# A change to a kernel

A Trainium2 kernel in raw Bass. Each change is traced through the code before it is run; then its result is given, and at the end why.

## The inputs

From the reference program:

~~~python
kernel_name = 'mk_xattn_ffn_d4_seqx_r8_f9d2dc'
~~~

The reference program's inputs, by name, type and shape:

~~~text
x: float32 [16, 128, 256]
ctx_2048: float32 [16, 128, 256]
fside_S2_0: float32 [128]
mask_SxS2_bc0: bool [128, 128]
mask_BxS2_bk0: bool [16, 128]
L0_xattn_Wq: float32 [256, 256]
L0_xattn_bq: float32 [256]
L0_xattn_Wk: float32 [64, 256]
L0_xattn_bk: float32 [64]
L0_xattn_Wv: float32 [64, 256]
L0_xattn_bv: float32 [64]
L0_xattn_Wo: float32 [256, 256]
L0_xattn_bo: float32 [256]
L0_ffn_w_gate: float32 [1024, 256]
L0_ffn_w_up: float32 [1024, 256]
L0_ffn_w_down: float32 [256, 1024]
L1_xattn_k: float32 [16, 256]
L1_ffn_w_norm: float32 [256]
L1_ffn_w_router: float32 [256, 32]
L1_ffn_w_gate: float32 [32, 256, 176]
L1_ffn_w_up: float32 [32, 256, 176]
L1_ffn_w_down: float32 [32, 176, 256]
L1_ffn_sw_gate: float32 [256, 704]
L1_ffn_sw_up: float32 [256, 704]
L1_ffn_sw_down: float32 [704, 256]
L1_ffn_w_shared_gate: float32 [256, 1]
L2_xattn_Wq: float32 [256, 256]
L2_xattn_Wk: float32 [64, 256]
L2_xattn_Wv: float32 [64, 256]
L2_xattn_Wfc: float32 [256, 256]
L2_xattn_bfc: float32 [256]
L2_ffn_Wr: float32 [16, 256]
L2_ffn_bias: float32 [16]
L2_ffn_Wg: float32 [16, 256, 128]
L2_ffn_Wu: float32 [16, 256, 128]
L2_ffn_Wd: float32 [16, 128, 256]
L2_ffn_sWg: float32 [256, 128]
L2_ffn_sWu: float32 [256, 128]
L2_ffn_sWd: float32 [128, 256]
L3_ffn_gate_kernel: float32 [256, 8]
L3_ffn_wi_0: float32 [8, 256, 256]
L3_ffn_wi_1: float32 [8, 256, 256]
L3_ffn_wo: float32 [8, 256, 256]
~~~

## The kernel

This version passes the check below. Parts that the changes do not touch are left out, as marked.

~~~python
import itertools
from contextlib import ExitStack, contextmanager
import numpy as np
import concourse.bass as bass
from concourse import mybir
P = 128
B = 16
T = B * P
D = 256
KC = D // P
H, HD = 32, 8
G = 8
# ... lines 13 to 63 left out
def after(t, n):
    return not isinstance(t, int) or t >= n
def ahead(t, n, total=B):
    return not isinstance(t, int) or t + n < total
EPS_Q = float(np.float32(1e-5))
FF = 1024
# ... lines 70 to 75 left out
RING = 4
X_PART = 2
EXPERTS = {"l2f": (16, 128), "l3f": (8, 256)}
class Core:
    def __init__(self, nc, ctx, dram):
# ... lines 81 to 103 left out
        self.identb = self.sb("identb", [P, P], BF16)
# ... lines 105 to 130 left out
    def ps(self, name, shape, dt=F32, ctx=None):
# ... lines 132 to 147 left out
    def xt(self, b):
        return self.x[:, bass.ds(b * D, D)]
def keep_busy(pe, core, out, n):
    for _ in range(n):
        pe.matmul(out[:, 0:W4].rearrange("p (r k) -> p r k", r=4), core.identb[:, :],
                  core.identb[:, :].unsqueeze(1).broadcast_to([P, 4, P]), start=True, stop=True)
def row_stats(dve, core, b):
    dve.bn_stats(core.six[:, bass.ds(b, 1), :].rearrange("p a s -> p (a s)"), core.xt(b))
# ... lines 156 to 166 left out
def normalise(dve, core, out, b):
    return dve.tensor_scalar(out, core.xt(b), core.stats[:, bass.ds(b, 1), 0], core.rstd[:, bass.ds(b, 1)],
# ... lines 169 to 173 left out
def load_inputs(core):
    nc, dram = core.nc, core.dram
    with core.stage() as st:
        const = core.sem("load_const", st)
        band = core.sb("load_band", [P, 4, R], F32, st)
        ps_kv = core.ps("load_ps_kv", [P, W4], F32, st)
# ... lines 180 to 202 left out
        def _(act):
            act.wait_ge(s["kv_put"], 1)
            act.activation(a["kvT0"][:, :], ps_kv[:, 0:P], ACT.Identity, bias=a["bias_kv"][:, :]).then_inc(s["kv_done"], 1)
        @block.gpsimd
        def _(pool):
            pool.memset(core.minus_half[:, :], -0.5).then_inc(const, 1)
            pool.memset(core.ident[:, :], 0.0).then_inc(const, 1)
            pool.memset(core.identb[:, :], 0.0).then_inc(const, 1)
            pool.wait_ge(const, 3)
            for m in (core.ident, core.identb):
# ... lines 213 to 237 left out
def load_ahead(core, sp, b):
    if b < 3:
        for half in range(2):
            sp.dma_start(core.ffn_raw[b][:, half * FF:half * FF + FF],
                         core.dram[("l0f_wg", "l0f_wu", "l0f_wd")[b]][:, half * FF:half * FF + FF]).then_inc(core.ffn_in[b], 16)
# ... lines 243 to 251 left out
def hold_experts(core, name, ctx):
    E, FE = EXPERTS[name]
    FCH = min(FE, P)
    core.experts[name] = (core.sb(f"{name}_w_gu_all", [P, E * KC * 2 * FE], F32, ctx),
                          core.sb(f"{name}_w_d_all", [FCH, E * (FE // FCH) * D], F32, ctx))
def load_experts(core, sp, name):
    w_gu_all, w_d_all = core.experts[name]
    E = EXPERTS[name][0]
    for buf, key in ((w_gu_all, "w_gu"), (w_d_all, "w_d")):
        sp.dma_start(buf[:, :].rearrange("p (e n) -> p e n", e=E), core.dram[f"{name}_{key}"]
                     .rearrange("e p c n -> p e (c n)")).then_inc(core.experts_in[name], 16)
V_STEP = P + 16
def gqa_attention(core, name, w, masked):
    nc, dram = core.nc, core.dram
    with core.stage() as st:
# ... lines 267 to 298 left out
        ps_s = [core.ps(f"{name}_ps_s{s}", [P, W4], F32, st) for s in range(4)]
        ps_t = [core.ps(f"{name}_ps_t{s}", [P, W4], F32, st) for s in range(2)]
        ps_o = core.ps(f"{name}_ps_o", [P, W4], F32, st)
        ps_io = core.ps(f"{name}_ps_io", [P, W4], F32, st)
# ... lines 303 to 330 left out
        def _(sp):
            def load_ctx(b, u):
                sp.dma_start(ctxT[u][:, :, :], dram["ctxT"][bass.ds(b, 1)].rearrange("a p c t -> p (a c) t"))\
                  .then_inc(ctx_in[u], 16)
            def keep_k(b, u):
                sp.wait_ge(kv_done, b + 1)
                sp.dma_start(core.k_rows[bass.ds(b, 1)].rearrange("a g t -> (a g) t"), kvT[u][G * HD:P, :])\
                  .then_inc(k_out, 16)
            def load_k(b, u):
# ... lines 340 to 342 left out
                for c in range(KC):
                    rows = core.k_rows[bass.ds(b, 1), c * 32:c * 32 + 32, :].rearrange("a g t -> (a g) t")
                    sp.dma_start(kT[u][:, c, :], rows.unsqueeze(1).broadcast_to([32, R, P])).then_inc(k_in[u], 16)
            def turn(b, u):
                keep_k(b, u)
                if ahead(b, 2):
# ... lines 349 to 377 left out
        def _(pool):
# ... lines 379 to 387 left out
            def spread(b, u):
                if after(b, 2):
                    pool.wait_ge(s_put, b * G - G)
                if masked:
                    pool.tensor_tensor(mask[u][:, :], pair_neg[:, :], pad_neg[:, bass.ds(b * P, P)], ALU.add)\
# ... lines 393 to 424 left out
        def _(dve):
            def sum_weights(n, half):
                dve.wait_ge(core.ffn_in[n], 16 * (half + 1))
                dve.tensor_reduce(core.w_sum[:, 2 * n + half:2 * n + half + 1], core.ffn_raw[n][:, half * FF:half * FF + FF],
# ... lines 429 to 481 left out
            def batch(b, u):
                if ahead(b, 2):
# ... lines 484 to 492 left out
                if masked and isinstance(b, int) and b == 0:
# ... lines 494 to 499 left out
                if masked and isinstance(b, int) and 2 <= b <= 4:
# ... lines 501 to 512 left out
                if masked and isinstance(b, int) and b == 0:
# ... lines 514 to 518 left out
                if masked and isinstance(b, int):
# ... lines 520 to 549 left out
        def _(act):
# ... lines 551 to 558 left out
            def copy_kv(b, u):
# ... lines 560 to 563 left out
                if masked:
                    act.activation(kvT[u][:, :], ps_io[:, D:D + P], ACT.Identity, bias=bias_kv[:, :]).then_inc(kv_done, 1)
                else:
                    act.activation(kvT[u][:, :], ps_io[:, D:D + P], ACT.Copy).then_inc(kv_done, 1)
            def copy_q(b, u):
# ... lines 569 to 571 left out
                for c in range(KC):
                    src = ps_io[:, D + c * P:D + c * P + P]
                    if masked:
                        act.activation(qT[u][:, c, :], src, ACT.Identity, bias=bias_q[:, c:c + 1]).then_inc(q_done, 1)
# ... lines 576 to 583 left out
            def exps(b, c):
                for j in range(4):
# ... lines 586 to 589 left out
                    for r in range(R):
                        last = act.activation(prob[4 * c + j][:, r * P:r * P + P], ps_s[j][:, r * P:r * P + P], ACT.Exp,
                                              bias=neg_max[:, j, r:r + 1])
# ... lines 593 to 605 left out
            def batch(b, u):
                exps(b, 0)
                if ahead(b, 1):
# ... lines 609 to 615 left out
                if ahead(b, 2):
# ... lines 617 to 631 left out
        def _(pe):
# ... lines 633 to 650 left out
            def turn_v(b, u):
                pe.wait_ge(kv_done, min(b + 2, B) if isinstance(b, int) else b + 2)
# ... lines 653 to 662 left out
            def masks(b, c, u, j):
# ... lines 664 to 669 left out
                pe.matmul(ps_s[j][:, :].rearrange("p (r k) -> p r k", r=R), core.identb[:, :],
# ... lines 671 to 710 left out
            def turn_attn(b, u):
                pe.wait_ge(attn_done, b + 1)
                if ahead(b, 2):
# ... lines 714 to 719 left out
            def project_out(b):
# ... lines 721 to 723 left out
                pe.wait_ge(kv_done, min(b + 5, B) if isinstance(b, int) else b + 5)
# ... lines 725 to 727 left out
            def batch(b, u):
# ... lines 729 to 738 left out
                if ahead(b, 1):
# ... lines 740 to 753 left out
                if ahead(b, 1):
                    masks(b + 1, 0, 1 - u, 0)
                if ahead(b, 2):
# ... lines 757 to 759 left out
                if ahead(b, 1):
# ... lines 761 to 763 left out
                if ahead(b, 1):
# ... lines 765 to 767 left out
                if ahead(b, 1):
# ... lines 769 to 792 left out
def channel_attention(core, name):
    nc, dram = core.nc, core.dram
    CH, CD = 8, 16
    with core.stage() as st:
# ... lines 797 to 815 left out
        ps_s = [core.ps(f"{name}_ps_s{s}", [P, W4], F32, st) for s in range(4)]
        ps_t = [core.ps(f"{name}_ps_t{s}", [P, W4], F32, st) for s in range(2)]
        ps_o = core.ps(f"{name}_ps_o", [P, D], F32, st)
        ps_out = core.ps(f"{name}_ps_out", [P, D], F32, st)
# ... lines 820 to 828 left out
        def _(sp):
            def load_ctx(b, u):
                sp.dma_start(ctxT[u][:, :, :], dram["ctxT"][bass.ds(b, 1)].rearrange("a p c t -> p (a c) t"))\
                  .then_inc(ctx_in[u], 16)
                sp.dma_start(ctx[u][:, :], dram["ctx"][bass.ds(b, 1)].rearrange("a p d -> p (a d)"))\
# ... lines 834 to 843 left out
        def _(pool):
# ... lines 845 to 851 left out
            def gather(t):
                for k in range(K):
                    pool.indirect_dma_start(
                        out=got[t % RING][:, k, :], out_offset=None, in_=core.results[0:core.carried_rows, :],
                        in_offset=bass.IndirectOffsetOnAxis(ap=from_slot[:, t, k:k + 1], axis=0))\
# ... lines 857 to 900 left out
        def _(dve):
# ... lines 902 to 906 left out
            def keep_stats(t):
                dve.tensor_tensor(core.stats[:, bass.ds(t, 1), :].rearrange("p a s -> p (a s)"), mean_var[:, :],
# ... lines 909 to 948 left out
            def batch(b, u):
                look = after(b, READY - 2) and ahead(b, 2)
# ... lines 951 to 976 left out
        def _(act):
# ... lines 978 to 983 left out
            def exps(b, c, j):
# ... lines 985 to 988 left out
                for m in range(2):
                    last = act.activation(prob[4 * c + j][:, m * D:m * D + D], ps_s[j][:, m * D:m * D + D], ACT.Exp,
                                          bias=neg_max[:, j, m:m + 1])
# ... lines 992 to 1002 left out
            def batch(b, u):
                for c in range(2):
# ... lines 1005 to 1015 left out
                    if c == 1 and ahead(b, 1):
# ... lines 1017 to 1105 left out
def hadamard_ffn(core, name):
    nc, dram = core.nc, core.dram
    with core.stage() as st:
# ... lines 1109 to 1116 left out
        magic, clip_at, top_level = (sb(n, [P, 1]) for n in ("magic", "clip_at", "top_level"))
# ... lines 1118 to 1120 left out
        xq = sb("xq", [P, D], BF16)
        xqT = [sb(f"xqT{u}", [P, KC, P], BF16) for u in range(2)]
        a_max, a_rec = ([sb(f"{n}{u}", [P, 1]) for u in range(2)] for n in ("a_max", "a_rec"))
        deq = [sb(f"deq{u}", [P, 2]) for u in range(2)]
        b_max, b_rec = sb("b_max", [P, 1]), sb("b_rec", [P, 1])
        b_deq = [sb(f"b_deq{u}", [P, 1]) for u in range(2)]
        gate = sb("gate", [P, FF])
        prod = [sb(f"prod{u}", [P, FF]) for u in range(2)]
        fly = sb("fly", [P, FF])
        mixed = [sb(f"mixed{u}", [P, FF]) for u in range(2)]
        mixedT = sb("mixedT", [P, FF])
        hq = sb("hq", [P, FF], BF16)
        hqT = sb("hqT", [P, FF], BF16)
        ps_g = core.ps(f"{name}_ps_g", [P, FF], F32, st)
        ps_u = core.ps(f"{name}_ps_u", [P, FF], F32, st)
        ps_t = core.ps(f"{name}_ps_t", [P, W4], F32, st)
# ... lines 1137 to 1143 stand in the diff
         hqT_put, hqT_done, y_put, x_done) = (sem(n) for n in (
             "const_done", "xq_done", "deq_done", "xqT_put",
             "xqT_done", "gate_put", "up_put", "silu_done", "prod_done", "mixed_done", "mixT_put", "mixT_done",
             "had_put", "b_scale", "round_done", "hq_done", "hqT_put", "hqT_done", "y_put", "x_done"))
        rstd_done, shift_done, normed, x_scaled, x_rounded = (sem(n) for n in (
            "rstd_done", "shift_done", "normed", "x_scaled", "x_rounded"))
        zeroed = sem("zeroed")
        block = st.enter_context(nc.Block())
        @block.sync
        def _(sp):
            sp.wait_ge(zeroed, 1)
            sp.dma_start(core.results[:, :].rearrange("(n p) d -> p n d", p=P),
                         core.zeros[:, :].unsqueeze(1).broadcast_to([P, 4 * B + 1, D])).then_inc(core.cleared, 16)
        @block.gpsimd
        def _(pool):
            rstd_in_parts(pool, core, rstd_done)
            pool.memset(core.zeros[:, :], 0.0).then_inc(zeroed, 1)
            for n, value in ((magic, MAGIC), (clip_at, MAGIC + 127.0), (top_level, 127.0)):
                pool.memset(n[:, :], value).then_inc(const_done, 1)
# ... lines 1163 to 1169 stand in the diff
                        pool.drain()
                    pool.tensor_tensor(o[:, :, 0, :], v[:, :, 0, :], v[:, :, 1, :], ALU.add)
                    last = pool.tensor_tensor(o[:, :, 1, :], v[:, :, 0, :], v[:, :, 1, :], ALU.subtract)
                last.then_inc(mixed_done, 1)
            over_tiles(pool, butterflies)
        @block.vector
        def _(dve):
            def shifts(lo, hi):
                dve.scalar_tensor_tensor(out=shift[:, lo:hi], in0=core.stats[:, lo:hi, 0], scalar=-1.0, in1=core.rstd[:, lo:hi],
                                         op0=ALU.mult, op1=ALU.mult).then_inc(shift_done, 1)
            def measure_x(t, u):
                dve.wait_ge(normed, t + 1)
                dve.tensor_reduce(a_max[u][:, :], xn[u][:, :], AX.X, ALU.max, apply_absolute_value=True)
# ... lines 1183 to 1191 left out
            def gate_times_up(t, u):
                dve.wait_ge(silu_done, t + 1)
# ... lines 1194 to 1198 left out
            def scale_h(t, u):
                dve.wait_ge(had_put, t + 1)
                dve.tensor_reduce(b_max[:, :], ps_f[:, :], AX.X, ALU.max, apply_absolute_value=True)
                dve.drain()
                dve.tensor_scalar(b_max[:, :], b_max[:, :], 32 * EPS_Q, 1.0 / 128, ALU.max, ALU.mult)
                dve.drain()
                dve.tensor_scalar(b_deq[u][:, :], b_max[:, :], w_mean[:, 2:3], 1.0 / 32, ALU.mult, ALU.mult)
                dve.reciprocal(b_rec[:, :], b_max[:, :]).then_inc(b_scale, 1)
            def quantise_h(t):
                dve.wait_ge(round_done, t + 1)
                if after(t, 1):
                    dve.wait_ge(hqT_put, 2 * t)
                dve.tensor_scalar(hq[:, :], ps_f[:, :], MAGIC, 127.0, ALU.subtract, ALU.min).then_inc(hq_done, 1)
            def add_to_x(t, u):
                dve.wait_ge(y_put, t + 1)
                dve.scalar_tensor_tensor(out=core.xt(t), in0=ps_y, scalar=b_deq[u][:, :], in1=core.xt(t),
                                         op0=ALU.mult, op1=ALU.add).then_inc(x_done, 1)
                dve.drain()
                row_stats(dve, core, t)
# ... lines 1218 to 1226 stand in the diff
            dve.wait_ge(rstd_done, 1)
            shifts(0, FIRST)
            measure_x(0, 0)
            dve.wait_ge(rstd_done, 2)
            shifts(FIRST, B)
            measure_x(1, 1)
            gate_times_up(0, 0)
            measure_x(2, 0)
            gate_times_up(1, 1)
            measure_x(3, 1)
            over_x_pipe(dve, tile)
            finish_rows(dve, core, 0, B - 1)
# ... lines 1239 to 1241 left out
        def _(act):
            def norm(t, u):
                act.activation(xn[u][:, :], core.xt(t), ACT.Identity, bias=shift[:, bass.ds(t, 1)],
                               scale=core.rstd[:, bass.ds(t, 1)]).then_inc(normed, 1)
            def round_x(t, u):
                act.wait_ge(x_scaled, t + 1)
                if after(t, 1):
                    act.wait_ge(xq_done, t)
                act.activation(xr[:, :], xn[u][:, :], ACT.Identity, bias=magic[:, :], scale=a_rec[u][:, :])\
                    .then_inc(x_rounded, 1)
            def clip_x(t):
                act.wait_ge(x_rounded, t + 1)
                if after(t, 1):
                    act.wait_ge(xqT_put, t)
                act.activation(xq[:, :], xr[:, :], ACT.Relu, bias=clip_at[:, :], scale=-1.0).then_inc(xq_done, 1)
            def copy_xqT(t, u):
# ... lines 1258 to 1264 stand in the diff
                act.wait_ge(deq_done, 2 * t + 2)
                if after(t, 1):
                    act.wait_ge(prod_done, t)
                act.activation(gate[:, :], ps_g[:, :], ACT.Silu, scale=deq[u][:, 0:1]).then_inc(silu_done, 1)
            def copy_mixedT(t, half):
                act.wait_ge(mixT_put, 2 * t + half + 1)
                if after(t, 1) and half == 0:
                    act.wait_ge(had_put, t)
                act.activation(mixedT[:, half * W4:half * W4 + W4], ps_t[:, :], ACT.Copy).then_inc(mixT_done, 1)
            def round_h(t):
                act.wait_ge(b_scale, t + 1)
                act.activation(ps_f[:, :], ps_f[:, :], ACT.Identity, bias=magic[:, :], scale=b_rec[:, :])\
                    .then_inc(round_done, 1)
            def copy_hqT(t, half):
                act.wait_ge(hqT_put, 2 * t + half + 1)
                if after(t, 1) and half == 0:
                    act.wait_ge(y_put, t)
                act.activation(hqT[:, half * W4:half * W4 + W4], ps_hqT, ACT.Copy).then_inc(hqT_done, 1)
# ... lines 1283 to 1302 stand in the diff
            act.wait_ge(const_done, 3)
            round_x(0, 0)
            clip_x(0)
            round_x(1, 1)
            copy_xqT(0, 0)
            clip_x(1)
            norm(2, 0)
            copy_xqT(1, 1)
            silu(0, 0)
            round_x(2, 0)
            clip_x(2)
            act.wait_ge(shift_done, 2)
            norm(3, 1)
# ... lines 1316 to 1323 stand in the diff
        @block.tensor
        def _(pe):
            def turn_xq(t, u):
                pe.wait_ge(xq_done, t + 1)
# ... lines 1328 to 1336 stand in the diff
                    pe.wait_ge(xqT_done, t + 1)
                for ps, w, free, put in ((ps_g, gate_w, silu_done, gate_put), (ps_u, up_w, prod_done, up_put))[which:which + 1]:
                    if after(t, 1):
                        pe.wait_ge(free, t)
                    for h in range(2):
                        for c in range(KC):
                            last = pe.matmul(ps[:, h * W4:h * W4 + W4], xqT[u][:, c, :], w[:, c, h * W4:h * W4 + W4],
                                             start=(c == 0), stop=(c == KC - 1))
                    last.then_inc(put, 1)
            def turn_mixed(t, u, half):
                if half == 0:
                    pe.wait_ge(mixed_done, t + 1)
                if half or after(t, 1):
                    pe.wait_ge(mixT_done, 2 * t + half)
                for c in range(half * NF // 2, (half + 1) * NF // 2):
                    at = (c % (NF // 2)) * P
                    last = pe.transpose(ps_t[:, at:at + P], mixed[u][:, c * P:c * P + P], core.ident[:, :])
                last.then_inc(mixT_put, 1)
            def transform(t, half):
                if half == 0:
                    pe.wait_ge(mixT_done, 2 * t + 2)
                    if after(t, 1):
                        pe.wait_ge(hq_done, t)
                for c in range(half * NF // 2, (half + 1) * NF // 2):
                    last = pe.matmul(ps_f[:, c * P:c * P + P], mixedT[:, c * P:c * P + P], had[:, :], start=True, stop=True)
                if half:
                    last.then_inc(had_put, 1)
            def turn_hq(t, half):
                if half == 0:
# ... lines 1366 to 1373 stand in the diff
                    at = half * W4 + c * P
                    last = pe.transpose(ps_hqT[:, c * P:c * P + P], hq[:, at:at + P], core.identb[:, :])
# ... lines 1376 to 1397 stand in the diff
            turn_xq(0, 0)
            turn_xq(1, 1)
            gate_up(0, 0, 0)
            gate_up(0, 0, 1)
# ... lines 1402 to 1407 stand in the diff
            down(B - 1)
def gated_long_conv(core, name):
    nc, dram = core.nc, core.dram
    NH, N8 = 16, 8
    COLS = B * N8 * N8
    with core.stage() as st:
        def sb(n, shape, dt=F32, c=st):
            return core.sb(f"{name}_{n}", shape, dt, c)
        def sem(n):
            return core.sem(f"{name}_{n}", st)
        ctxT, taps = core.ctxT, core.taps
        vT = sb("vT", [P, KC, B, P])
# ... lines 1420 to 1426 left out
        with ExitStack() as ph:
# ... lines 1428 to 1432 left out
            ps = [core.ps(f"{name}_ps_x{u}", [P, W4], F32, ph) for u in range(2)]
            ps_sum = [core.ps(f"{name}_ps_sum{u}", [P, W4], F32, ph) for u in range(2)]
            block = ph.enter_context(nc.Block())
            @block.sync
            def _(sp):
                def load(b, r):
                    if after(b, RING):
                        sp.wait_ge(weighed, b - (RING - 1))
                    sp.dma_start(ctx[r][:, :], dram["ctx"][bass.ds(b, 1)].rearrange("a p d -> p (a d)"))\
                      .then_inc(ctx_in[r], 16)
                over_ring(sp, load, B, RING)
# ... lines 1444 to 1451 left out
            def _(dve):
# ... lines 1453 to 1473 left out
                def tile(b, r):
                    if ahead(b, 1):
# ... lines 1476 to 1482 left out
            def _(act):
                def norm(b):
                    u = b % 2
                    if b >= 2:
                        act.wait_ge(gated, b - 1)
                        act.wait_ge(xnT_put, b - 1)
                    act.activation(xn[u][:, :], core.xt(b), ACT.Identity, bias=shift[:, b:b + 1],
                                   scale=core.rstd[:, b:b + 1]).then_inc(xn_done, 1)
                def copy_xnT(b):
                    act.wait_ge(xnT_put, b + 1)
                    act.activation(vT[:, :, b, :], ps[b % 2][:, 0:D].rearrange("p (c t) -> p c t", c=KC), ACT.Copy)\
                        .then_inc(xnT_done, 1)
                act.wait_ge(shift_done, 1)
                norm(0)
                norm(1)
                for b in range(B):
# ... lines 1499 to 1501 left out
                    if b + 2 < B:
                        norm(b + 2)
            @block.tensor
            def _(pe):
                def turn(b, u):
# ... lines 1507 to 1509 left out
                    for c in range(KC):
                        last = pe.transpose(ps[u][:, c * P:c * P + P], xn[u][:, c * P:c * P + P], core.ident[:, :])
# ... lines 1512 to 1522 left out
        with ExitStack() as ph:
# ... lines 1524 to 1526 left out
            ps = [[core.ps(f"{name}_ps_y{u}{c}", [P, COLS], F32, ph) for c in range(KC)] for u in range(2)]
            block = ph.enter_context(nc.Block())
            @block.gpsimd
            def _(pool):
                pool.wait_ge(core.conv_in, 16 * (KC + 3))
                def outer(h, u):
                    for c in range(KC):
                        i_rows = vT[:, c, :, bass.ds(h * N8, N8)].unsqueeze(2).broadcast_to([P, B, N8, N8])
                        j_rows = ctxT[:, c, :, bass.ds(h * N8, N8)].unsqueeze(3).broadcast_to([P, B, N8, N8])
# ... lines 1536 to 1541 left out
            def _(act):
                act.wait_ge(core.conv_in, 16 * (KC + 3))
                def stage(h, u):
                    if after(h, 2):
                        act.wait_ge(y_put, h * 2 - 2)
                    act.activation(tap[u][:, :], taps[:, bass.ds(h, 1), :].rearrange("p a l -> p (a l)"), ACT.Copy)\
# ... lines 1548 to 1550 left out
            def _(pe):
                def conv(h, u):
                    pe.wait_ge(tap_done, h + 1)
                    for c in range(KC):
# ... lines 1555 to 1557 left out
                        for n in range(2):
                            cols = slice(n * W4, n * W4 + W4)
                            for m in range(c + 1):
                                last = pe.matmul(ps[u][c][:, cols], tap[u][:, (c - m) * P:(c - m) * P + P],
# ... lines 1562 to 1565 left out
            def _(dve):
                dve.wait_ge(core.conv_in, 16 * (KC + 3))
                def gate(h, u):
                    for c in range(KC):
                        dve.wait_ge(y_put, h * 2 + c + 1)
                        x1 = ctxT[:, c, :, bass.ds(h * N8, N8)].unsqueeze(2).broadcast_to([P, B, N8, N8])
                        if after(h, 1):
                            dve.wait_ge(fold_done, h * 2 - 1 + c)
                        dve.tensor_tensor(z[c][:, :].rearrange("p (b j i) -> p b j i", b=B, i=N8),
                                          ps[u][c][:, :].rearrange("p (b j i) -> p b j i", b=B, i=N8), x1, ALU.mult)\
                           .then_inc(z_done, 1)
                    for c in range(KC):
                        dve.wait_ge(z_done, h * 2 + c + 1)
                        dve.tensor_reduce(outT[:, c, :, bass.ds(h * N8, N8)],
# ... lines 1580 to 1582 left out
        with ExitStack() as ph:
            ps = [core.ps(f"{name}_ps_o{u}", [P, W4], F32, ph) for u in range(2)]
            block = ph.enter_context(nc.Block())
            @block.vector
            def _(dve):
                for b in range(B):
# ... lines 1589 to 1591 left out
                    dve.tensor_tensor(core.xt(b), core.xt(b), ps[b % 2][:, 0:D], ALU.add).then_inc(x_done, 1)
# ... lines 1593 to 1596 left out
            def _(pe):
                for b in range(B):
                    if b >= 2:
                        pe.wait_ge(x_done, b - 1)
                    for c in range(KC):
                        last = pe.transpose(ps[b % 2][:, c * P:c * P + P], outT[:, c, b, :], core.ident[:, :])
                    last.then_inc(out_put, 1)
LAG = 6
def moe_ffn(core, name, E, K, FE, capacity=None, shared=0, rms=False, biased=False, renorm=False, top_softmax=False,
            final=False, late=False):
    nc, dram = core.nc, core.dram
    NT = E * capacity // P if capacity else (T * K + E * (P - 1)) // P
    FCH = FE // 2 if FE > P else FE
    NJ = FE // FCH
    NL = E + (1 if rms else 0)
    FS = -(-shared // P)
    push = final or bool(capacity)
    NG = GOT if push else RING
    NS = 3 if push else 2
    XR = 2 * RING if push and capacity else RING
    with core.stage() as st:
# ... lines 1618 to 1625 left out
        prob = sb("prob", [P, B, E])
# ... lines 1627 to 1629 left out
        expert = sb("expert", [P, E])
        onehot = sb("onehot", [P, B, K, E], BF16)
        pair = sb("pair", [P, K // 2, B, E], BF16)
        chosen = sb("chosen", [P, 2 * B, E], BF16)
        before, onesb = sb("before", [P, P], BF16), sb("onesb", [P, P], BF16)
        place = sb("place", [P, B, E])
# ... lines 1636 to 1649 left out
        at_place = got_all[:, 0:B * K * E].rearrange("p (t k e) -> p t k e", t=B, k=K)
        in_tile = got_all[:, B * K * E:B * K * E + B * K * NS * NT // 2].bitcast(BF16)            .rearrange("p (s i j) -> p s i j", s=NS, j=NT)
# ... lines 1652 to 1660 left out
        if capacity:
            w_gu = [sb(f"w_gu{r}", [P, KC, 2 * FE]) for r in range(RING)]
            w_d = [sb(f"w_d{r}", [FCH, NJ, D]) for r in range(RING)]
        else:
            w_gu_all, w_d_all = core.experts[name]
            ew_in = core.experts_in[name]
            tiles, ends, base = sb("tiles", [P, E]), sb("ends", [P, E]), sb("base", [P, E])
            ones_e = sb("ones_e", [P, E])
            past = sb("past", [P, NT, E])
            owner, owner_i = sb("owner", [P, NT]), sb("owner_i", [P, NT], I32)
        if biased:
            bias = sb("bias", [P, E])
# ... lines 1673 to 1683 left out
        ps_x = [core.ps(f"{name}_ps_x{u}", [P, D], F32, st) for u in range(2)]
        ps_l = core.ps(f"{name}_ps_l", [P, W4], F32, st)
        ps_p = core.ps(f"{name}_ps_p", [P, W4], F32, st)
        ps_r = (ps_l, ps_p)
        ps_g = [core.ps(f"{name}_ps_g{u}", [P, W4], F32, st) for u in range(2)]
        ps_u = [core.ps(f"{name}_ps_u{u}", [P, W4], F32, st) for u in range(2)]
# ... lines 1690 to 1719 left out
        n_const = 7 if capacity else 8
# ... lines 1721 to 1729 left out
        def row_of_tile(t):
            return rows[:, bass.ds(t, 1), :].rearrange("p a d -> p (a d)")
# ... lines 1732 to 1736 left out
        def _(sp):
            sp.dma_start(router[:, :, :], dram[f"{name}_router"]).then_inc(w_in, 16)
            if biased:
                sp.dma_start(bias[:, :], dram[f"{name}_bias"].partition_broadcast(P)).then_inc(w_in, 16)
# ... lines 1741 to 1751 left out
            def store(j, u):
                sp.wait_ge(y_copied, j + 1)
                sp.dma_start(results[bass.ds(j * P, P), :], y_sb[u][:, :]).then_inc(y_out[u], 16)
            def load_down(j, r):
                if after(j, RING):
                    sp.wait_ge(yd_put, j - (RING - 1))
                sp.dma_start(w_d[r][:, :, :], dram[f"{name}_w_d"][bass.ds(j, 1)]
                             .rearrange("e p c n -> p (e c) n")).then_inc(down_in[r], 16)
            def load(j, r):
                if capacity:
                    if after(j, RING):
                        sp.wait_ge(gu_put, j - (RING - 1))
                    sp.dma_start(w_gu[r][:, :, :], dram[f"{name}_w_gu"][bass.ds(j, 1)]
                                 .rearrange("e p c n -> p (e c) n")).then_inc(gu_in[r], 16)
                if capacity and after(j, 1):
                    load_down(j - 1, (r - 1) % RING)
                if after(j, LAG) and not push:
                    store(j - LAG, (r - LAG) % RING)
# ... lines 1770 to 1775 left out
            if capacity:
                over_ring(sp, load, NT, RING, 2)
# ... lines 1778 to 1788 left out
            else:
                over_ring(sp, load, NT, RING, 2)
                if capacity:
# ... lines 1792 to 1800 left out
        def _(pool):
# ... lines 1802 to 1816 left out
            pool.iota(expert[:, :], [[1, E]], base=0, channel_multiplier=0, allow_small_or_imprecise_dtypes=True)\
# ... lines 1818 to 1826 left out
            if not capacity:
# ... lines 1828 to 1837 left out
            def put_results(j):
# ... lines 1839 to 1842 left out
                pool.indirect_dma_start(
                    out=results, out_offset=bass.IndirectOffsetOnAxis(ap=to_row[:, j:j + 1], axis=0),
# ... lines 1845 to 1847 left out
            for j in range(NT):
# ... lines 1849 to 1853 left out
                pool.indirect_dma_start(
                    out=xin[j % XR][:, :], out_offset=None, in_=core.rows,
                    in_offset=bass.IndirectOffsetOnAxis(ap=tokens[:, j:j + 1], axis=0)).then_inc(xin_in[j % XR], 16)
# ... lines 1857 to 1865 left out
            for t in range(NG if late else B):
                if t >= NG:
                    pool.wait_ge(added, t - (NG - 1))
                for k in range(K):
                    pool.indirect_dma_start(
                        out=got[t % NG][:, k, :], out_offset=None, in_=results,
                        in_offset=bass.IndirectOffsetOnAxis(ap=from_slot[:, t, k:k + 1], axis=0))\
                        .then_inc(got_in[t % NG], 16)
        @block.vector
        def _(dve):
# ... lines 1876 to 1890 left out
            def keep_logits(t):
                dve.wait_ge(l_put, t + 1)
                if biased:
                    dve.tensor_tensor(logit[:, t, :], ps_r[t % 2][:, 0:NL], bias[:, :], ALU.add).then_inc(l_done, 1)
                else:
                    dve.tensor_copy(logit[:, t, :], ps_r[t % 2][:, 0:NL]).then_inc(l_done, 1)
            def rank(t):
                dve.max(top[:, t, :], logit[:, t, 0:E])
            def name_experts(t):
                dve.max_index(top_i[:, t, :], top[:, t, :], logit[:, t, 0:E])
# ... lines 1901 to 1923 left out
            for k in range(K):
                dve.tensor_tensor(onehot[:, :, k, :], expert[:, :].unsqueeze(1).broadcast_to([P, B, E]),
                                  topf[:, :, k:k + 1].broadcast_to([P, B, E]), ALU.is_equal)
# ... lines 1927 to 1935 left out
            if not top_softmax:
                dve.tensor_tensor(prob[:, :, :], logit[:, :, 0:E], best.broadcast_to([P, B, E]), ALU.subtract)
# ... lines 1938 to 1940 left out
            if capacity:
                where = ps_p[:, 0:B * E].rearrange("p (t e) -> p t e", t=B)
            else:
                dve.wait_ge(counted, 1)
                dve.tensor_scalar(tiles[:, :], ps_l[:, 0:E], 127.0, 1.0 / P, ALU.add, ALU.mult)
# ... lines 1946 to 1956 left out
                dve.tensor_tensor(place[:, :, :], ps_p[:, 0:B * E].rearrange("p (t e) -> p t e", t=B),
                                  base[:, :].unsqueeze(1).broadcast_to([P, B, E]), ALU.add)
# ... lines 1959 to 1965 left out
            if capacity:
                dve.tensor_scalar(fits[:, :, :], spot[:, :, :], float(capacity), None, ALU.is_lt)
                dve.tensor_scalar(spot2[:, :, :], spot[:, :, :], float(capacity - 1), None, ALU.min)
                dve.drain()
                dve.scalar_tensor_tensor(out=spot[:, :, :], in0=topf[:, :, 0:K], scalar=float(capacity),
# ... lines 1971 to 1979 left out
            with nc.allow_low_precision(reason="whole numbers under 256"):
# ... lines 1981 to 1999 left out
            if not capacity:
                dve.tensor_tensor(past[:, :, :], tile_no[:, :].unsqueeze(2).broadcast_to([P, NT, E]),
                                  ends[:, :].unsqueeze(1).broadcast_to([P, NT, E]), ALU.is_ge)
# ... lines 2003 to 2005 left out
                dve.tensor_scalar(owner_i[:, :], owner[:, :], float(E - 1), None, ALU.min).then_inc(owner_done, 1)
# ... lines 2007 to 2028 left out
            if not capacity:
# ... lines 2030 to 2062 left out
            def mul(j, u):
# ... lines 2064 to 2066 left out
                dve.tensor_tensor(h_sb[u][:, :], ps_g[u][:, FE:2 * FE], act_sb[u][:, :], ALU.mult).then_inc(e_mul, 1)
# ... lines 2068 to 2072 left out
            def expert_tile(j, r):
                if ahead(j, 1, NT):
# ... lines 2075 to 2132 left out
        def _(act):
            def norm(t):
                if t >= RING:
                    act.wait_ge(row_done, t - (RING - 1))
                act.activation(xn[t % RING][:, :], core.xt(t), ACT.Identity, bias=shift[:, t:t + 1],
                               scale=core.rstd[:, t:t + 1]).then_inc(normed, 1)
# ... lines 2139 to 2144 left out
            def early_step(n):
# ... lines 2146 to 2149 left out
                act.activation(s_act[n % 2][0:m, :], ps_g[n % 2][0:m, :], ACT.Silu)
                act.activation(s_up[n % 2][0:m, :], ps_u[n % 2][0:m, :], ACT.Copy).then_inc(s_silu, 1)
            def rescale(t):
                act.activation(core.xt(t), core.xt(t), ACT.Identity, bias=shift[:, t:t + 1],
                               scale=grow[:, t:t + 1]).then_inc(rescaled, 1)
            if rms:
                act.wait_ge(shift_done, 1)
                for t in range(RING):
                    norm(t)
            for t in range(B):
# ... lines 2160 to 2162 left out
                if rms and t + RING < B:
                    norm(t + RING)
# ... lines 2165 to 2170 left out
            if rms:
                act.activation(gate_f[:, :], logit[:, :, E], ACT.Exp, scale=-1.0).then_inc(gate_e, 1)
# ... lines 2173 to 2183 left out
            with nc.allow_low_precision(reason="whole numbers under 256"):
# ... lines 2185 to 2201 left out
            def silu(j, u):
                act.wait_ge(gu_put, j + 1)
                if after(j, 2):
                    act.wait_ge(e_mul, j - 1)
                act.activation(act_sb[u][:, :], ps_g[u][:, 0:FE], ACT.Silu).then_inc(e_silu, 1)
# ... lines 2207 to 2212 left out
            def expert_tile(j, r):
                if ahead(j, 2, NT):
                    copy_in(j + 2, r % 2)
                if ahead(j, 1, NT):
                    silu(j + 1, (r + 1) % 2)
# ... lines 2218 to 2220 left out
            silu(0, 0)
            over_ring(act, expert_tile, NT, RING)
            for n in range(early_steps, 4 * FS):
# ... lines 2224 to 2229 left out
                act.activation(s_act[n % 2][0:m, :], ps_g[n % 2][0:m, :], ACT.Silu).then_inc(s_silu, 1)
        @block.tensor
        def _(pe):
# ... lines 2233 to 2247 left out
            def shared_gu(n):
# ... lines 2249 to 2254 left out
                for ps, w in ((ps_g, sw_g), (ps_u, sw_u)):
                    for c in range(KC):
                        last = pe.matmul(ps[n % 2][0:m, :], w[:, c, f * P:f * P + m], xT[:, c, q * W4:q * W4 + W4],
# ... lines 2258 to 2292 left out
            for d in range(B):
                last = pe.matmul(ps_p[:, 0:B * E], onesb[:, :] if d else before[:, :], flat[:, (B - d) * E:(2 * B - d) * E],
                                 start=(d == 0), stop=(d == B - 1))
            last.then_inc(place_put, 1)
            if not capacity:
                pe.wait_ge(l_done, B)
                for t in range(B):
                    last = pe.matmul(ps_l[:, 0:E], onesb[:, :], chosen[:, B + t, :], start=(t == 0), stop=(t == B - 1))
# ... lines 2301 to 2305 left out
                pe.wait_ge(pair_marked, 1)
            for t in range(B):
                pe.wait_ge(time_marked, t + 1)
                pe.wait_ge(row_marked, t + 1)
                for k in range(K):
                    last = pe.matmul(ps_p[:, 0:NS * NT].rearrange("p (s j) -> p s j", s=NS), in_row[t % RING][:, k, :],
                                     in_tile[:, :, t * K + k, :],
                                     start=(t + k == 0), stop=(t * K + k == B * K - 1))
                last.then_inc(tokens_put, 1)
                if t == B // 2 and in_front:
                    shared_gu(bounds[2])
            for n in range(bounds[2] + (in_front > 0), bounds[3]):
# ... lines 2318 to 2326 stand in the diff
                    pe.wait_ge(in_copied, j - 1)
                for c in range(KC):
                    last = pe.transpose(ps_x[r % 2][:, c * P:c * P + P], xin[r][:, c * P:c * P + P], core.ident[:, :])
                last.then_inc(in_turned, 1)
# ... lines 2331 to 2337 stand in the diff
                if after(j, 2):
                    pe.wait_ge(e_mul, j - 1)
                for c in range(KC):
                    w = w_gu[r][:, c, :] if capacity else w_gu_all[:, bass.ds(e * (KC * 2 * FE) + c * 2 * FE, 2 * FE)]
                    last = pe.matmul(ps_g[r % 2][:, 0:2 * FE], xinT[r % 2][:, c, :], w, start=(c == 0), stop=(c == KC - 1))
                last.then_inc(gu_put, 1)
            def turn_h(j, u):
                pe.wait_ge(e_mul, j + 1)
                if after(j, 2):
                    pe.wait_ge(h_copied, j - 1)
                for c in range(NJ):
                    last = pe.transpose(ps_u[u][0:FCH, c * P:c * P + P], h_sb[u][:, c * FCH:(c + 1) * FCH], core.ident[:, :])
                last.then_inc(h_turned, 1)
# ... lines 2351 to 2357 stand in the diff
                if after(j, 1):
                    pe.wait_ge(y_copied, j)
                for c in range(NJ):
                    w = w_d[r][:, c, :] if capacity else w_d_all[:, bass.ds(e * (NJ * D) + c * D, D)]
                    last = pe.matmul(ps_l[:, 0:D], hT_sb[r % 2][:, c, :], w, start=(c == 0), stop=(c == NJ - 1))
                last.then_inc(yd_put, 1)
            def expert_tile(j, r):
                if ahead(j, 2, NT):
# ... lines 2366 to 2371 stand in the diff
            if not capacity:
# ... lines 2373 to 2378 stand in the diff
            over_ring(pe, expert_tile, NT, XR)
            down(NT - 1, (NT - 1) % RING)
            if shared:
                pe.wait_ge(e_mul, NT)
                pe.wait_ge(h_copied, NT)
                pe.wait_ge(y_copied, NT)
                shared_down(0)
                for n in range(early_steps, 3 * FS):
                    shared_gu(n)
                shared_down(1)
                for n in range(max(3 * FS, early_steps), 4 * FS):
                    shared_gu(n)
                shared_down(2)
                shared_down(3)
STAGES = {
    "L1F": lambda core: moe_ffn(core, "l1f", 32, 4, 176, capacity=128, shared=704, rms=True),
# ... lines 2395 to 2406 left out
    core.second_sb = {n: core.sb(f"l2a_{n}", shape, F32, ctx) for n, shape in (
        ("wq", [P, KC, D]), ("wkv", [P, KC, P]), ("ctxT0", [P, KC, P]))}
    core.second_sem = {n: ctx.enter_context(core.nc.semaphore(f"l2a_{n}")) for n in ("w_in", "ctx_in0")}
# ... lines 2410 to 2416 left out
    core.carried = {"got": core.sb("l2f_got", [P, RING * K * D], F32, ctx),
                    "weight": core.sb("l2f_weight", [P, B, K], F32, ctx),
                    "from_slot": core.sb("l2f_from_slot", [P, B, K], U32, ctx)}
def build(nc, dram, out, stages):
    with ExitStack() as ctx:
        core = Core(nc, ctx, dram)
        core.out = out
        load_inputs(core)
        for s in stages:
# ... lines 2426 to 2430 left out
            if s in HOLDS:
                held = ctx.enter_context(ExitStack())
                hold_experts(core, HOLDS[s], held)
# ... lines 2434 to 2436 left out
            if s in ("L2F", "L3F"):
                held.close()
# ... lines 2439 to 2502 left out
~~~

## The check

Each version is built for the chip and then run in the instruction-level simulator with its race detector on. The run must end, and the outputs must be finite and agree with the reference within bounds. A version can fail by a data race, a semaphore race, a deadlock, NaN or inf, wrong values, a read of memory that it has not written, or a refusal by the build. The simulator fills memory that was never written with NaN and refuses most reads of bytes that still belong to an earlier tile. The race detector takes semaphore waits and drains, with what follows from them, as order. Queue order serves between TensorE's matmuls and transposes, except in the row-tile case below; on another engine it does not order a compute instruction's write after an earlier compute instruction's read, whatever the distance. It also counts as data races, when nothing orders them, two engines on one PSUM bank and 32-partition quadrant, reads included; two matmuls from different row tiles of one tiling mode into one bank and quadrant; and two Pool instructions in which different Q7 cores both read or both write the same 16 partitions, the cores being counted from each operand's start partition. A wait on an engine's compute instruction covers its earlier compute instructions. Most reads of SBUF or PSUM bytes last written under another tensor's name are refused, padding included.

## Change 1, to the kernel above

~~~diff
--- before.py
+++ after.py
@@ -1137,7 +1137,9 @@
         ps_q = core.ps(f"{name}_ps_q", [P, W4], F32, st)
         ps_f = core.ps(f"{name}_ps_f", [P, FF], F32, st)
         ps_hqT = ps_q[:, 0:D].bitcast(BF16)
-        ps_xqT = ps_q[:, 0:P].bitcast(BF16)
+        first_xqT, later_xqT = (ps[:, 0:P].bitcast(BF16) for ps in (ps_q, ps_g))
+        def ps_xqT(t):
+            return first_xqT if isinstance(t, int) and t < 4 else later_xqT
         ps_y = ps_q[:, D:2 * D]
         (const_done, xq_done, deq_done, xqT_put, xqT_done, gate_put,
          up_put, silu_done, prod_done, mixed_done, mixT_put, mixT_done, had_put, b_scale, round_done, hq_done,
@@ -1163,7 +1165,7 @@
             def butterflies(t, u):
                 pool.wait_ge(prod_done, t + 1)
                 if after(t, 2):
-                    pool.wait_ge(mixT_put, t - 1)
+                    pool.wait_ge(mixT_put, 2 * t - 2)
                 for n, (src, dst) in enumerate(((prod[u], fly), (fly, prod[u]), (prod[u], mixed[u]))):
                     v, o = (m[:, :].rearrange("p (a two c) -> p a two c", two=2, c=P << n) for m in (src, dst))
                     if n:
@@ -1218,9 +1220,9 @@
             def tile(t, u):
                 if ahead(t, 2):
                     gate_times_up(t + 2, u)
-                scale_h(t, u)
                 if ahead(t, 4):
                     measure_x(t + 4, u)
+                scale_h(t, u)
                 if after(t, 1):
                     add_to_x(t - 1, 1 - u)
                 quantise_h(t)
@@ -1258,7 +1260,7 @@
                 act.wait_ge(xqT_put, t + 1)
                 if after(t, 2):
                     act.wait_ge(up_put, t - 1)
-                act.activation(xqT[u][:, :, :].rearrange("p c t -> p (c t)"), ps_xqT, ACT.Identity, bias=top_level[:, :],
+                act.activation(xqT[u][:, :, :].rearrange("p c t -> p (c t)"), ps_xqT(t), ACT.Identity, bias=top_level[:, :],
                                scale=-1.0).then_inc(xqT_done, 1)
             def silu(t, u):
                 act.wait_ge(gate_put, t + 1)
@@ -1283,20 +1285,21 @@
             def tile(t, u):
                 copy_mixedT(t, 0)
                 copy_mixedT(t, 1)
-                if ahead(t, 2):
-                    silu(t + 2, u)
+                if ahead(t, 3):
+                    silu(t + 3, 1 - u)
                 if after(t, 1):
                     copy_hqT(t - 1, 0)
+                if ahead(t, 4):
+                    round_x(t + 4, u)
+                if after(t, 1):
                     copy_hqT(t - 1, 1)
-                if ahead(t, 3):
-                    copy_xqT(t + 3, 1 - u)
+                if ahead(t, 4):
+                    clip_x(t + 4)
+                if ahead(t, 5):
+                    norm(t + 5, 1 - u)
                 round_h(t)
                 if ahead(t, 4):
-                    round_x(t + 4, u)
-                if ahead(t, 5):
-                    norm(t + 5, 1 - u)
-                if ahead(t, 4):
-                    clip_x(t + 4)
+                    copy_xqT(t + 4, u)
             act.wait_ge(shift_done, 1)
             norm(0, 0)
             norm(1, 1)
@@ -1316,8 +1319,10 @@
             copy_xqT(2, 0)
             silu(1, 1)
             round_x(3, 1)
+            clip_x(3)
             norm(4, 0)
-            clip_x(3)
+            copy_xqT(3, 1)
+            silu(2, 0)
             over_x_pipe(act, tile)
             copy_hqT(B - 1, 0)
             copy_hqT(B - 1, 1)
@@ -1328,9 +1333,9 @@
                 if after(t, 1):
                     pe.wait_ge(xqT_done, t)
                 if after(t, 4):
-                    pe.wait_ge(hqT_done, 2 * t - 6)
+                    pe.wait_ge(silu_done, t)
                 for c in range(KC):
-                    last = pe.transpose(ps_xqT[:, c * P:c * P + P], xq[:, c * P:c * P + P], core.identb[:, :])
+                    last = pe.transpose(ps_xqT(t)[:, c * P:c * P + P], xq[:, c * P:c * P + P], core.identb[:, :])
                 last.then_inc(xqT_put, 1)
             def gate_up(t, u, which):
                 if which == 0:
@@ -1366,8 +1371,8 @@
                     pe.wait_ge(hq_done, t + 1)
                     if after(t, 1):
                         pe.wait_ge(x_done, t)
-                    if ahead(t, 3):
-                        pe.wait_ge(xqT_done, t + 4)
+                    else:
+                        pe.wait_ge(xqT_done, 4)
                 else:
                     pe.wait_ge(hqT_done, 2 * t + 1)
                 for c in range(NF // 2):
@@ -1376,22 +1381,22 @@
                 last.then_inc(hqT_put, 1)
             def down(t):
                 pe.wait_ge(hqT_done, 2 * t + 2)
-                if ahead(t, 4):
-                    pe.wait_ge(xqT_done, t + 5)
                 for c in range(NF):
                     last = pe.matmul(ps_y, hqT[:, c * P:c * P + P], down_w[:, c, :], start=(c == 0), stop=(c == NF - 1))
                 last.then_inc(y_put, 1)
             def tile(t, u):
-                for half in range(2):
-                    turn_mixed(t, u, half)
-                    if ahead(t, 2):
-                        gate_up(t + 2, u, half)
+                turn_mixed(t, u, 0)
+                if ahead(t, 3):
+                    gate_up(t + 3, 1 - u, 0)
+                turn_mixed(t, u, 1)
                 for half in range(2):
                     transform(t, half)
                     if after(t, 1):
                         turn_hq(t - 1, half)
                 if ahead(t, 3):
-                    turn_xq(t + 3, 1 - u)
+                    gate_up(t + 3, 1 - u, 1)
+                if ahead(t, 4):
+                    turn_xq(t + 4, u)
                 if after(t, 1):
                     down(t - 1)
             pe.wait_ge(core.had_in, 16)
@@ -1402,6 +1407,9 @@
             turn_xq(2, 0)
             gate_up(1, 1, 0)
             gate_up(1, 1, 1)
+            turn_xq(3, 1)
+            gate_up(2, 0, 0)
+            gate_up(2, 0, 1)
             over_long_pipe(pe, tile)
             turn_hq(B - 1, 0)
             turn_hq(B - 1, 1)
@@ -2318,9 +2326,11 @@
                 shared_gu(n)
             if shared:
                 pe.wait_ge(s_silu, early_steps)
-            def owner_of(j):
-                return nc.values_load(owner_i[0:1, bass.ds(j, 1)], engines=(mybir.EngineType.PE,), min_val=0,
-                                      max_val=E - 1, skip_runtime_bounds_check_because="a count, held under E")
+            owners = [] if capacity else [pe.alloc_register(f"{name}_owner{r}") for r in range(RING)]
+            def load_owner(j, r):
+                pe.load(owners[r % RING], owner_i[0:1, bass.ds(j, 1)])
+            def owner_of(r):
+                return pe.snap(owners[r % RING], min_val=0, max_val=E - 1)
             def turn_in(j, r):
                 pe.wait_ge(xin_in[r], (j - r) * (16 // XR) + (16 + xin_before[r]))
                 if after(j, 2):
@@ -2331,7 +2341,7 @@
             def gate_up(j, r):
                 r = r % RING
                 if not capacity:
-                    e = owner_of(j)
+                    e = owner_of(r)
                 if capacity:
                     pe.wait_ge(gu_in[r], (j - r) * (16 // RING) + 16)
                 pe.wait_ge(in_copied, j + 1)
@@ -2351,7 +2361,7 @@
             def down(j, r):
                 r = r % RING
                 if not capacity:
-                    e = owner_of(j)
+                    e = owner_of(r)
                 if capacity:
                     pe.wait_ge(down_in[r], (j - r) * (16 // RING) + 16)
                 pe.wait_ge(h_copied, j + 1)
@@ -2366,6 +2376,8 @@
                     turn_in(j + 2, (r + 2) % XR)
                 if ahead(j, 1, NT):
                     gate_up(j + 1, (r + 1) % XR)
+                if ahead(j, 2, NT) and not capacity:
+                    load_owner(j + 2, r + 2)
                 turn_h(j, r % 2)
                 if after(j, 1):
                     down(j - 1, (r - 1) % XR)
@@ -2373,6 +2385,8 @@
                 pe.wait_ge(owner_done, 1)
                 pe.wait_ge(ew_in, 32)
                 keep_busy(pe, core, ps_u[0], 10)
+                load_owner(0, 0)
+                load_owner(1, 1)
             turn_in(0, 0)
             turn_in(1, 1)
             gate_up(0, 0)
~~~

### Trace

1. Hunks in order.
- H1: `ps_xqT(t)` is bank `ps_q` for t<4, otherwise the first bank of `ps_g` (bytes 0..511, bf16).
- H2: Pool's wait on `mixT_put` goes from `t-1` to `2t-2`.
- H3: DVE tile runs `measure_x(t+4)` before `scale_h(t)`.
- H4: `copy_xqT` reads `ps_xqT(t)`.
- H5: ACT tile reordered; `silu(t+3)`, `copy_xqT(t+4)`.
- H6: ACT prologue gains `copy_xqT(3,1)`, `silu(2,0)`.
- H7: `turn_xq` waits `silu_done>=t` in place of `hqT_done`.
- H8: `turn_hq` waits `xqT_done>=4` at t=0 only.
- H9: `down` loses its `xqT_done` wait.
- - H9, H10: PE tile uses `gate_up(t+3)`, `turn_xq(t+4)`; the prologue is extended.
- - H11 to H15: MoE owners are held in 4 PE registers, loaded ahead.

2. H1, H4, H7: `ps_g` bank 0, now shared. Do the accesses stay ordered?
- `turn_xq(s)`, s≥4, waits `silu_done>=s`, so silu(s-1) has read `ps_g`. It also waits `xqT_done>=s`, so copy(s-1) is finished.
- `copy_xqT(s)` waits `xqT_put>=s+1`.
- `gate_up(s,·,0)` waits `xqT_done>=s+1` before it overwrites the bank, with `start=(c==0)`.
- silu(s) waits `gate_put>=s+1`.
- Only PE and ACT touch `ps_g`, and the chain is closed. The name stays `ps_g`, and the bytes are written before the copy reads them.
- t=4 arises as `t+4` in tile 0, int or register, and both select `later_xqT`. Tiles 0..3 arise only in the prologues, as ints. PE and ACT agree.

3. H8, H9: bank `ps_q`. The last xqT use is copy(3), which brings `xqT_done` to 4. `turn_hq(0,0)` waits for that, and the later `down(0)` follows on PE. `turn_hq(t,0)` waits `x_done>=t`, which covers DVE's read of `ps_y`. `down(t)` waits `hqT_done>=2t+2`, which covers ACT's reads. The removed `hqT_done` wait guarded only `ps_q`, which `turn_xq(s≥4)` no longer writes.

4. H2: `butterflies(t)` writes `mixed[u]`, last read by `turn_mixed(t-2)`, whose second half brings `mixT_put` to 2(t-2)+2 = 2t-2. The count matches. At t=2 it needs 2 (PE tile 0), and at t=15 it needs 28 (tile 13). `turn_mixed(t-2)` needs only `mixed_done>=t-1`, so no cycle forms.

5. Prologue progress. ACT: ..., copy_xqT(2), silu(1), round_x(3), clip_x(3), norm(4,0), copy_xqT(3,1), silu(2,0).
- silu(1) needs `prod_done>=1` from `gate_times_up(0)`, which precedes `measure_x(2)` on DVE.
- round_x(3) needs measure_x(3), which follows gate_times_up(1), which needs silu(1): already issued.
- clip_x(3) needs `xqT_put>=3`, from turn_xq(2).
- copy_xqT(3,1) needs `xqT_put>=4` and `up_put>=2`. PE issues gate_up(1,1,1), then turn_xq(3), which needs `xq_done>=4` and `xqT_done>=3`: both met.
- gate_up(2,0,0) needs `silu_done>=2`, and gate_up(2,0,1) needs `prod_done>=2`. silu(2) needs `gate_put>=3`, `prod_done>=2`, `deq_done>=6`. All come from earlier work.
- norm(4,0) overwrites `xn[0]`, read by round_x(2): clip_x(2) waited `x_rounded>=3`, and round_x(2) waited `x_scaled>=3` for DVE's read.

6. Tile 0, run across the engines.
- PE turn_mixed(0,0) needs butterflies(0); ACT copies half 0.
- PE gate_up(3,1,0) needs `xqT_done>=4`, `silu_done>=3`, both from the prologue.
- turn_mixed(0,1), then copy_mixedT(0,1).
- DVE gate_times_up(2) brings `prod_done` to 3. ACT silu(3,1) needs that, `gate_put>=4`, and `deq_done>=8` from measure_x(3).
- DVE measure_x(4) needs `normed>=5`, from the prologue, so round_x(4) proceeds. clip_x(4) needs `xqT_put>=4`: met. norm(5,1) follows.
- PE transform(0), DVE scale_h(0), ACT round_h(0).
- PE gate_up(3,1,1) needs `prod_done>=3`. turn_xq(4) needs `xq_done>=5`, `xqT_done>=4`, `silu_done>=4`: all met.
- copy_xqT(4,0) needs `xqT_put>=5`, `up_put>=3`.
With the old DVE order the trip would also close; with the new one measure_x depends on nothing later.

7. Middle tile t=5.
- DVE gate_times_up(7) needs silu(7) from ACT tile 4 and the up product from PE tile 4.
- ACT silu(8) needs `prod_done>=8`, from that call.
- PE transform(5,0) waits `hq_done>=5`, from quantise_h(4) at the end of DVE tile 4, which needs round_h(4) and `hqT_put>=8` (PE tile 4).
- turn_hq(4,0) needs `x_done>=4`, from add_to_x(3) in DVE tile 4. ACT copy_hqT(4,0) needs `y_put>=4`, from down(3).
- round_x(9) needs measure_x(9), second in DVE tile 5, which needs norm(9) from ACT tile 4.
- turn_hq(4,1) follows copy_hqT(4,0); copy_hqT(4,1) follows it; down(4) ends PE tile 5.
- DVE add_to_x(4) waits on down(4), which sits behind turn_xq(9), which needs clip_x(9) and silu(8): neither depends on add_to_x(4).
No cycle appears.

8. Last tiles. `ahead(t,3)` holds to t=12 and `ahead(t,4)` to t=11 on both PE and ACT, so tile 15 gets its transpose, copy, gate and silu. The bodies of `over_x_pipe` and `over_long_pipe`, which set the peeled tiles, are left out. ACT already used `ahead(t,5)` and DVE `ahead(t,4)`; PE's `down(t-1)` used `ahead(t-1,4)`, true to t=12, whereas the new `ahead(t,4)` is true to t=11 only. If tile 12 were in a register loop, `turn_xq(16)` would wait for ever; the printed lines do not show this.

9. Double-buffered SBUF under the new distances.
- `deq[u]`: measure_x(t+4) writes parity t. silu(t+2) read it, and gate_times_up(t+2) waited `silu_done>=t+3` just before. silu(t+3) reads the other parity.
- `a_rec[u]`: round_x(t+2) read it before norm(t+4), and `normed>=t+5` covers ACT's earlier instructions.
- `xqT[u]`: copy(s) waits `up_put>=s-1`, which covers gate_up(s-2).
- `xn`: norm(t+5) now follows clip_x(t+4), whose `x_rounded>=t+5` covers round_x(t+3), itself behind `x_scaled`.
- `xr`, `xq`, `gate`, `prod` keep their count waits; the rest of gate_times_up is left out.
- - H3 puts measure_x between gate_times_up and scale_h.

10. H11 to H15, registers. Owner j goes to slot j%4: slots 0 and 1 after `owner_done`, then j+2 in tile j. In tile 0, gate_up(1) reads slot 1 and slot 2 is loaded. In tile 2, gate_up(3) reads slot 3, slot 0 takes owner 4, and down(1) reads slot 1; slot 0 was last read by down(0) in tile 1. In tile 5, gate_up(6) reads slot 2, slot 3 is loaded, down(4) reads slot 0. The last load is j=NT-1; `down(NT-1,(NT-1)%RING)` finds it intact. Values pass through `snap`, and `owner_i` is clamped to E-1 before `owner_done`. Whether four more registers fit, the Trainium skill does not say. With capacity no register is used.

11. Weighing. No printed line yields a race, cycle or wrong index. The riskiest new access is the bf16 transpose into `ps_g` bank 0, closed by `pe.wait_ge(silu_done, t)` and by `pe.wait_ge(xqT_done, t + 1)` in gate_up. Residual risk lies in the unseen peeling of PE's loop and the register calls. The forecast is a pass.

Verdict before the run: it passes the check (chance of passing: 70 in 100).

### Result

The version passed the check. It also gave the right result on a Trainium2 chip.

## Why change 1 passed

A near version failed with a data race:

~~~text
RaceCondition: Single-core race (core 0)
WRITE(l0f_mixed0) without proper synchronization with prior op READ(l0f_mixed0) which is PE instruction #1209, but this WRITE is only synchronized with PE instructions through #1204.
Prior Instruction I-3651 :  PE Matmult wait:S[l0f_mixT_done]>=1 out=[dt.float32@l0f_ps_t_set:[[512, 128], [1, 128]]] in=[dt.float32@ident_set:[[128, 128], [1, 128]], dt.float32@l0f_mixed0_set+512:[[1024, 128], [1, 128]]] start_tensor_calc=True stop_tensor_calc=True is_transpose=True tile_size=(128, 128) tile_position=(0, 0) 
[cut]
~~~

From that version to this one:

~~~diff
--- before.py
+++ after.py
@@ -1166,5 +1166,5 @@
                 pool.wait_ge(prod_done, t + 1)
                 if after(t, 2):
-                    pool.wait_ge(mixT_put, t - 1)
+                    pool.wait_ge(mixT_put, 2 * t - 2)
                 for n, (src, dst) in enumerate(((prod[u], fly), (fly, prod[u]), (prod[u], mixed[u]))):
                     v, o = (m[:, :].rearrange("p (a two c) -> p a two c", two=2, c=P << n) for m in (src, dst))
~~~

The exposed place is `mixed[u]`: Pool's third butterfly of tile t overwrites what `turn_mixed(t-2)` transposes. `mixT_put` rises once per half, so both halves are done at 2(t-2)+2, which is what `pool.wait_ge(mixT_put, 2 * t - 2)` asks. The deciding rule is the check's, applied in the message: a write on another engine needs a wait that covers the earlier read.

The near version waits `t - 1`, which at t=2 is 1: half 0 of tile 0 only. The message's prior read waits `l0f_mixT_done>=1` and reads `l0f_mixed0_set+512`, the first transpose of `turn_mixed(0, 0, 1)`. The write is ordered through #1204 and the read is #1209; the four instructions between are likely the matmuls of `gate_up(3, 1, 0)`. The write is likely from `butterflies(2, 0)`.

`t - 1` also stood in the earlier passing kernel. There `gate_up(t + 2, u, 1)` followed `turn_mixed(t, u, 1)` on PE, so Pool's `prod_done` wait likely covered both halves through `up_put` (that wait in `gate_times_up` is left out). The change moves `gate_up(2, 0, 1)` into the prologue, ahead of every `turn_mixed`, and removes that cover. The near version on a chip: not run.

The trace in hindsight. Step 4 decided it: 2t-2 gives 2 at t=2 and 28 at t=15. It did not find why `t - 1` had stopped being enough, and step 11 named the `ps_g` transpose as riskiest, while the near run failed on `mixed0`.

Step 4's "needs only `mixed_done>=t-1`" is false: `turn_mixed(t-2)` also waits `mixT_done`, at 2t-4 (none for tile 0) and 2t-3, and half 1 queues behind the gate half of `gate_up(t+1)` in PE tiles 0 to 12. No cycle results.

Steps 2, 5, 6, 7 and 9 rested on left-out lines of `measure_x` and `gate_times_up`. Step 6's claim about the old DVE order: not run. The pass settles step 8's doubt on loop peeling and step 10's on the registers.

To carry over. When a software pipeline moves a stage earlier on one engine's queue, recount every buffer-reuse wait downstream against the increments per tile (two, where the reader runs in halves and the semaphore rises once per half), since a loose count may have been covered only by the old queue order.
